# A change to a kernel

A Trainium2 kernel in raw Bass. Each change is traced through the code before it is run; then its result is given, and at the end why.

## The inputs

From the reference program:

~~~python
kernel_name = 'mk_adaln_ffn_d1_seqx_r4_1ecc4f'
~~~

The reference program's inputs, by name, type and shape:

~~~text
x: float32 [8, 256, 1024]
itok_B_2_6: int32 [8]
L0_cond_W_gate: float32 [2752, 1024]
L0_cond_W_up: float32 [2752, 1024]
L0_cond_W_down: float32 [1024, 2752]
L0_cond_A_gate: float32 [1, 16, 16, 1024]
L0_cond_B_gate: float32 [1, 16, 2752, 16]
L0_cond_A_up: float32 [1, 16, 16, 1024]
L0_cond_B_up: float32 [1, 16, 2752, 16]
L0_cond_A_down: float32 [1, 16, 16, 2752]
L0_cond_B_down: float32 [1, 16, 1024, 16]
L0_ffn_W_gate: float32 [1024, 8]
L0_ffn_b_gate: float32 [8]
L0_ffn_W_e: float32 [8, 1024, 1024]
L0_ffn_b_e: float32 [8, 1024]
~~~

## The kernel

This version passes the check below. Parts that the changes do not touch are left out, as marked.

~~~python
from contextlib import ExitStack
import concourse.bass as bass
from concourse import mybir
F32 = mybir.dt.float32
F32R = mybir.dt.float32r
BF16 = mybir.dt.bfloat16
I32 = mybir.dt.int32
U32 = mybir.dt.uint32
ALU = mybir.AluOpType
ACT = mybir.ActivationFunctionType
AX = mybir.AxisListType
T = 2048
H = 1024
F = 2752
NG = 4
NC = 22
# ... lines 17 to 24 stand in the diff
         (0, 6): S2 + 17, (0, 7): S2 + 18, (1, 0): S2 + 19, (1, 1): S2 + 20, (1, 2): S2 + 21}
class Jobs:
    def __init__(self):
        self.jobs = []
    def add(self, key, fn, *args):
        self.jobs.append((key, len(self.jobs), fn, args))
    def run(self, eng):
        for _, _, fn, args in sorted(self.jobs, key=lambda j: j[:2]):
# ... lines 33 to 37 left out
def unit_down(g, h, j):
    return g * NU + S2 + 11 * h + j
# ... lines 40 to 54 left out
def build(nc, xp, xn, wp, agu, bgu, bdn, itok, wgt, wgb, bg, we, be, cst_f, cst_i, ident_d, ut_d, out):
    pieces = piece_list()
    at = {p: i for i, p in enumerate(pieces)}
    LT = [(12 + t, h, t % 2) for h in range(2) for t in range(4)]
    LT_AT = {(q, h): m for m, (q, h, _) in enumerate(LT)}
    NP = len(pieces)
    ctx = ExitStack()
    with ctx:
        def sb(name, shape, dt):
            return ctx.enter_context(nc.sbuf_tensor(name, shape, dt))
        def sem(name):
            return ctx.enter_context(nc.semaphore(name))
# ... lines 67 to 70 left out
        RN = LO + 2 * LA
        R = sb("R", [128, RN], F32R)
        ring = sb("ring", [128, RW * 2048], F32R)
        TT = sb("TT", [96, 3, 512], F32R)
        raw = sb("raw", [128, RW, 1024], F32)
        AB = sb("AB", [128, 2240], F32)
        braw = AB[0:96, 0:1024].rearrange("p (a n) -> p a n", a=2)
        araw = AB[:, 1024:2240].rearrange("p (a n) -> p a n", a=2)
        ybuf = sb("ybuf", [128, 4, 1024], F32)
        sbuf2 = sb("sbuf2", [128, 4, 512], F32)
        ytp = sb("ytp", [128, 1024], F32)
        ident = sb("ident", [128, 128], F32)
        ut = sb("ut", [128, 256], BF16)
        cf = sb("cf", [128, 352], F32)
        ci = sb("ci", [128, 32], F32)
        wg_s = sb("wg_s", [128, 8, 8], F32)
        bg_s = sb("bg_s", [128, 8], F32)
        Lp = sb("Lp", [128, 2, 4, 8], F32)
        Lg = sb("Lg", [128, 16, 8], F32)
        mx = sb("mx", [128, 16, 8], F32)
        mi = sb("mi", [128, 16, 8], U32)
        lorai = sb("lorai", [128, 8], I32)
        loraf = sb("loraf", [128, 8], F32)
# ... lines 94 to 102 stand in the diff
        PS = ctx.enter_context(nc.psum_tensor("PS", [128, 8, 512], F32))
        def x_t(part, k):
            return R[:, XO + part * 4096 + k * 512: XO + part * 4096 + (k + 1) * 512]
        def act_t(c, part):
            o = AO + c * 1024 + part * 512
            return R[:, o:o + 512]
        def b_t(slot):
            return R[0:96, BO + slot * 512: BO + (slot + 1) * 512]
        def a_t(b):
            return R[:, LO + b * LA: LO + (b + 1) * LA]
        def ring_t(n, part):
            o = (n % RW) * 2048 + part * 1024
            return ring[:, o:o + 1024]
# ... lines 116 to 118 left out
        s_w0, s_w0h, s_w0l = sem("s_w0"), sem("s_w0h"), sem("s_w0l")
        s_c = sem("s_c")
        s_cb = sem("s_cb")
        s_init = sem("s_init")
        s_idx = sem("s_idx")
        s_raw = [sem(f"s_raw{i}") for i in range(RW)]
        s_hi, s_lo = sem("s_hi"), sem("s_lo")
        s_pe = sem("s_pe")
        s_silu, s_a, s_ah = sem("s_silu"), sem("s_a"), sem("s_ah")
        s_act, s_u21 = sem("s_act"), sem("s_u21")
        s_braw = [sem("s_braw0"), sem("s_braw1")]
        s_bh, s_bl = sem("s_bh"), sem("s_bl")
        s_ar, s_lh, s_ll = sem("s_ar"), sem("s_lh"), sem("s_ll")
# ... lines 132 to 138 stand in the diff
        s_x0 = sem("s_x0")
# ... lines 140 to 145 stand in the diff
        s_bias, s_zc, s_ba = sem("s_bias"), sem("s_zc"), sem("s_ba")
        s_gd = [sem(f"s_gd{i}") for i in range(3)]
        s_tp, s_tc, s_tlo = sem("s_tp"), sem("s_tc"), sem("s_tlo")
        s_blk, s_zr, s_sc = sem("s_blk"), sem("s_zr"), sem("s_sc")
# ... lines 150 to 159 stand in the diff
        block = ctx.enter_context(nc.Block())
        def logit_unit(o):
            return 2 * (o // 3)
        @block.sync
        def _(sp):
            def load(i):
                kind, a, b = pieces[i]
                if i >= RW:
                    sp.wait_ge(s_lo, i - RW + 1)
                if kind == "x":
                    src = xp[a * 4 + b]
                elif kind == "w":
                    src = wp[b]
                else:
                    src = we[a, b]
                sp.dma_start(raw[:, i % RW, :], src).then_inc(s_raw[i % RW], 16)
# ... lines 176 to 179 left out
                return "w", g + 1, logit_unit(4 * (s - 2) + 3) + 7
            def load_wb(n):
                if n >= 2:
                    sp.wait_ge(s_lm, 4 * (n - 1))
                sp.dma_start(ytp[:, (n % 2) * 512:(n % 2) * 512 + 512],
# ... lines 185 to 195 stand in the diff
                             be[ex].partition_broadcast(128)).then_inc(s_bias, 16)
            sp.dma_start(raw[:, 0, 0:512], wp[0][:, 0:512]).then_inc(s_w0, 16)
            load(1)
            sp.dma_start(raw[:, 0, 512:1024], wp[0][:, 512:1024]).then_inc(s_raw[0], 16)
            sp.dma_start(lorai[:, :], itok.partition_broadcast(128)).then_inc(s_c, 16)
            sp.dma_start(ci[:, :], cst_i).then_inc(s_c, 16)
            load(2)
            for dst, src in ((ident[:, :], ident_d), (ut[:, :], ut_d), (cf[:, :], cst_f), (wg_s[:, :, :], wgt),
                             (bg_s[:, :], bg.partition_broadcast(128))):
                sp.dma_start(dst, src).then_inc(s_cb, 16)
# ... lines 206 to 217 left out
        def ioa(ap):
            return bass.IndirectOffsetOnAxis(ap=ap, axis=0)
        def gather_a(e, g):
            if g == 0:
                e.wait_ge(s_idx, 3)
            else:
                e.wait_ge(s_ll, 2 * g)
            for b in range(2):
                e.indirect_dma_start(out=araw[:, b, :], out_offset=None, in_=agu,
                                     in_offset=ioa(idx_a[:, 2 * g + b:2 * g + b + 1])).then_inc(s_ar, 16)
        def gather_b(e, g, i):
# ... lines 229 to 231 left out
            if i < NC:
                for b in range(2):
                    e.indirect_dma_start(out=braw[:, n % 2, b * 256:(b + 1) * 256], out_offset=None, in_=bgu,
                                         in_offset=ioa(idx_b[0:96, 2 * g + b, i:i + 1])).then_inc(s_braw[n % 2], 16)
            else:
                h, b = divmod(i - NC, 2)
                e.indirect_dma_start(out=braw[:, n % 2, :], out_offset=None, in_=bdn,
                                     in_offset=ioa(idx_d[0:96, 2 * g + b, h:h + 1])).then_inc(s_braw[n % 2], 16)
        def braw_value(n):
            return 16 * sum(2 if m % 26 < NC else 1 for m in range(n % 2, n + 1, 2))
        def b_use(g, i):
            if i < NC:
                return unit_up(g, i)
            return unit_down(g, (i - NC) // 2, 10)
        def store_y(e, g, h, t0, t1):
            e.wait_ge(s_ya, 4 * g + 2 * h + (t1 + 1) // 2)
# ... lines 248 to 254 stand in the diff
                e.dma_start(out[T:T + 128, :], xn[0:128, :]).then_inc(s_x0, 16)
        for g in range(NG):
            pool.add(g * NU - 30, gather_a, g)
            for i in range(26):
                n = g * 26 + i
                p2 = n - 2
                pool.add(b_use(p2 // 26, p2 % 26) - 6 if n >= 2 else -20, gather_b, g, i)
            pool.add(g * NU + 10, lambda e, g=g: (e.wait_ge(s_pe, g * NU + 6), copy_x(e, g)))
            pool.add(g * NU + NU - 11, store_y, g, 0, 0, 4)
            if g < NG - 1:
                pool.add(g * NU + NU - 0.5, store_y, g, 1, 0, 4)
# ... lines 266 to 302 stand in the diff
        act = Jobs()
        dve = Jobs()
        def arrived(e, i):
            e.wait_ge(s_raw[i % RW], 16 * (i // RW + 1))
        def piece_dst(i, part):
# ... lines 308 to 317 left out
        def split_hi(e, i):
            kind, a, b = pieces[i]
            if i == 0:
                e.wait_ge(s_w0, 16)
                e.activation(ring_t(0, 0)[:, 0:512], raw[:, 0, 0:512], ACT.Copy).then_inc(s_w0h, 1)
                return
            if i == 1:
                arrived(e, 1)
                e.activation(piece_dst(1, 0), raw[:, 1, :], ACT.Copy).then_inc(s_w0h, 1)
                arrived(e, 0)
                e.activation(ring_t(0, 0)[:, 512:1024], raw[:, 0, 512:1024], ACT.Copy).then_inc(s_hi, 2)
# ... lines 329 to 338 left out
            e.activation(piece_dst(i, 0), raw[:, i % RW, :], ACT.Copy).then_inc(s_hi, 1)
        def split_lo(e, i):
            if i == 0:
                e.wait_ge(s_w0h, 1)
                e.tensor_tensor(ring_t(0, 1)[:, 0:512], raw[:, 0, 0:512], ring_t(0, 0)[:, 0:512],
                                ALU.subtract).then_inc(s_w0l, 1)
                return
            if i == 1:
                e.wait_ge(s_w0h, 2)
                e.tensor_tensor(piece_dst(1, 1), raw[:, 1, :], piece_dst(1, 0), ALU.subtract).then_inc(s_w0l, 1)
                e.wait_ge(s_hi, 2)
                e.tensor_tensor(ring_t(0, 1)[:, 512:1024], raw[:, 0, 512:1024], ring_t(0, 0)[:, 512:1024],
                                ALU.subtract).then_inc(s_lo, 2)
                return
            e.wait_ge(s_hi, i + 1)
            e.tensor_tensor(piece_dst(i, 1), raw[:, i % RW, :], piece_dst(i, 0), ALU.subtract).then_inc(s_lo, 1)
# ... lines 355 to 367 left out
        def a_hi(e, g):
            e.wait_ge(s_ar, 32 * (g + 1))
            e.wait_ge(s_init, 1)
            e.wait_ge(s_ba, 1)
            if g:
                e.wait_ge(s_pe, unit_down(g - 1, 0, 1) + 1)
            for b in range(2):
                e.activation(grp(a_t(b), 0), araw[:, b, :].rearrange("p (q m) -> p q m", m=16),
                             ACT.Copy).then_inc(s_lh, 1)
        def a_lo(e, g):
            for b in range(2):
                e.wait_ge(s_lh, 2 * g + b + 1)
                e.tensor_tensor(grp(a_t(b), 16), araw[:, b, :].rearrange("p (q m) -> p q m", m=16),
                                grp(a_t(b), 0), ALU.subtract).then_inc(s_ll, 1)
        def b_hi(e, n):
# ... lines 383 to 385 left out
            e.activation(b_t(n % 2), braw[:, n % 2, :], ACT.Copy).then_inc(s_bh, 1)
        def b_lo(e, n):
            e.wait_ge(s_bh, n + 1)
            m = b_t(n % 2)[32:64, :]
            e.tensor_tensor(m, braw[32:64, n % 2, :], m, ALU.subtract).then_inc(s_bl, 1)
# ... lines 391 to 396 left out
        def t_lo(e, g):
            e.wait_ge(s_th, 6 * g + 4)
            for q in range(2):
                e.scalar_tensor_tensor(out=TT[64:96, q, :], in0=PS[32 * q:32 * q + 32, 2, :], scalar=0.5,
                                       in1=TT[0:32, q, :], op0=ALU.mult, op1=ALU.subtract).then_inc(s_tl, 1)
        def td_hi(e, g):
            e.wait_ge(s_t, 2 * g + 2)
            for r in range(2):
                e.activation(TT[32 * r:32 * r + 32, 2, :], PS[0:32, 4, :], ACT.Copy, scale=0.5).then_inc(s_th, 1)
        def td_lo(e, g):
            e.wait_ge(s_th, 6 * g + 6)
            e.scalar_tensor_tensor(out=TT[64:96, 2, :], in0=PS[0:32, 4, :], scalar=0.5, in1=TT[0:32, 2, :],
                                   op0=ALU.mult, op1=ALU.subtract).then_inc(s_tl, 1)
        def silu(e, g, c):
# ... lines 411 to 414 left out
            bank = 2 * (c % 2)
            if c < NC - 1:
                e.activation(sbuf2[:, c % 2, :], PS[:, bank, :], ACT.Silu).then_inc(s_silu, 1)
            else:
                e.wait_ge(s_act, n)
                e.activation(sbuf2[0:64, c % 2, :], PS[0:64, bank, :], ACT.Silu).then_inc(s_silu, 1)
                e.activation(sbuf2[0:64, 2, :], PS[64:128, bank, :], ACT.Copy).then_inc(s_u21, 1)
        def gated(e, g, c):
            n = g * NC + c
            e.wait_ge(s_silu, n + 1)
            if n >= 2:
                e.wait_ge(s_act, n - 1)
            if c < NC - 1:
                e.wait_ge(s_pe, unit_up(g, c) + 1)
                e.tensor_tensor(sbuf2[:, 2 + c % 2, :], sbuf2[:, c % 2, :], PS[:, 2 * (c % 2) + 1, :],
                                ALU.mult).then_inc(s_a, 1)
            else:
                e.wait_ge(s_u21, g + 1)
                e.tensor_tensor(sbuf2[0:64, 2 + c % 2, :], sbuf2[0:64, c % 2, :], sbuf2[0:64, 2, :],
                                ALU.mult).then_inc(s_a, 1)
        def act_hi(e, g, c):
# ... lines 436 to 438 left out
            e.activation(act_t(c, 0)[0:p, :], sbuf2[0:p, 2 + c % 2, :], ACT.Copy).then_inc(s_ah, 1)
        def act_lo(e, g, c):
# ... lines 441 to 446 left out
            e.tensor_tensor(dst, sbuf2[0:p, 2 + c % 2, :], act_t(c, 0)[0:p, :], ALU.subtract).then_inc(s_act, 1)
        def y_out(e, g, h, tt, s):
            if tt < 3:
                e.wait_ge(s_z, g * 6 + h * 3 + tt + 1)
            else:
                e.wait_ge(s_pe, unit_down(g, h, 10) + 1)
            if g and h == 0:
                e.wait_ge(s_yst, 32 * g)
                e.wait_ge(s_lm, 64 * g)
            dst = ybuf[:, tt, h * 512:(h + 1) * 512]
            if s is s_ya:
                e.activation(dst, PS[:, 4 * h + tt, :], ACT.Copy).then_inc(s, 1)
            else:
                e.tensor_copy(dst, PS[:, 4 * h + tt, :]).then_inc(s, 1)
        def lt_copy(e, m):
            q, h, slot = LT[m]
            e.wait_ge(s_lt, m + 1)
            if m >= 2:
                e.wait_ge(s_lg, m - 1)
            e.activation(ytp[:, slot * 512:(slot + 1) * 512], PS[:, slot, :], ACT.Copy).then_inc(s_lc, 1)
# ... lines 467 to 475 left out
        def choice(e, g):
            e.wait_ge(s_L, 4 * (g + 1) if g < NG - 1 else 18)
            ts = slice(4 * g, 4 * g + 4)
            ids = mi[:, ts, 0:2].rearrange("p t (s o) -> p s t o", o=1)
            e.tensor_tensor(oh[:, :, ts, :], io8.rearrange("p (a b e) -> p a b e", a=1, b=1).to_broadcast([128, 2, 4, 8]),
                            ids.to_broadcast([128, 2, 4, 8]), ALU.is_equal).then_inc(s_oe, 1)
            e.wait_ge(s_oe, g + 1)
            e.tensor_tensor(msk[:, ts, :], oh[:, 0, ts, :], oh[:, 1, ts, :], ALU.add).then_inc(s_m, 1)
        def l_step(e, g, o):
# ... lines 485 to 494 left out
            e.tensor_tensor_reduce(out=PS[:, 5 + n % 3, :], in0=ybuf[:, tt, h * 512:(h + 1) * 512],
                                   in1=ytp[:, (s % 2) * 512:(s % 2) * 512 + 512], scale=1.0, scalar=0.0,
                                   op0=ALU.mult, op1=ALU.add, accum_out=Lp[:, h, tt, x:x + 1]).then_inc(s_lm, 1)
# ... lines 498 to 542 left out
        for q in range(12, 16):
            act.add(unit_down(NG - 1, 1, q - 11) + 0.06, lt_copy, LT_AT[q, 0])
            act.add(unit_down(NG - 1, 1, 10) + 0.2, lt_copy, LT_AT[q, 1])
            if q % 2:
                dve.add(unit_down(NG - 1, 1, 10) + 0.3, l_add, q - 1)
# ... lines 548 to 558 stand in the diff
                e.wait_ge(s_blk, b)
            tp = PS[:, 2 * (b % 2):2 * (b % 2) + 2, :].rearrange("p a n -> p (a n)")
            e.wait_ge(s_tlo, b)
            e.activation(ytp[:, :], tp, ACT.Copy)
            e.activation(ring_t(b % 2, 0), tp, ACT.Copy).then_inc(s_tc, 1)
        def blk_out(e, b):
            e.wait_ge(s_blk, b + 2)
            if b >= 2:
                e.wait_ge(s_sc, 16 * (b - 1))
            z = PS[:, 4 + 2 * (b % 2):6 + 2 * (b % 2), :]
            y = sbuf2[:, 2 * (b % 2):2 * (b % 2) + 2, :]
            e.activation(y, z, ACT.Copy).then_inc(s_zc, 1)
            e.wait_ge(s_ba, b + 2)
# ... lines 572 to 578 stand in the diff
            elif b < NB:
                with e.If(used > b):
                    fn(*args)
        @block.gpsimd
        def _(e):
            e.memset(R[:, LO:LO + LA].bitcast(F32), 0.0).then_inc(s_init, 1)
# ... lines 585 to 609 stand in the diff
                n[0] += 1
                ins.then_inc(s_v, 1)
                e.wait_ge(s_v, n[0])
            return link
        def adapter_rows(e):
            link = linker(e, 0)
            e.wait_ge(s_c, 32)
            link(e.tensor_copy(loraf[:, :], lorai[:, :]))
            link(e.scalar_tensor_tensor(out=idx_a[:, :], in0=loraf[:, :], scalar=128.0,
                                        in1=ci[:, 24:25].to_broadcast([128, 8]), op0=ALU.mult, op1=ALU.add))
            l3 = loraf[:, :].rearrange("p (b o) -> p b o", o=1)
            link(e.scalar_tensor_tensor(out=idx_b[:, :, :], in0=l3.to_broadcast([128, 8, NC]), scalar=352.0,
                                        in1=cB.rearrange("p (o c) -> p o c", o=1).to_broadcast([128, 8, NC]),
                                        op0=ALU.mult, op1=ALU.add))
            e.scalar_tensor_tensor(out=idx_d[:, :, :], in0=l3.to_broadcast([128, 8, 2]), scalar=32.0,
# ... lines 625 to 643 stand in the diff
                                 tri.rearrange("p (e j) -> p e j", j=8), ALU.mult))
            link(e.tensor_reduce(RT[:, 392:408], cmp2, AX.X, ALU.add))
# ... lines 646 to 651 stand in the diff
            with nc.allow_low_precision(reason="whole numbers under 2^13"):
                link(e.tensor_reduce(posi[:, 0, :].rearrange("p (s t) -> p s t", s=2), at_row, AX.X, ALU.add))
# ... lines 654 to 694 stand in the diff
                    i = at[("e", ex, k)]
                    arrived(e, i)
                    link(e.tensor_copy(s_w_t(ex, k, 0), raw[:, i % RW, :]))
                    e.tensor_tensor(s_w_t(ex, k, 1), raw[:, i % RW, :], s_w_t(ex, k, 0), ALU.subtract).then_inc(s_lo, 1)
        @block.tensor
        def _(e):
            def mm3(out_, hi, lo, whi, wlo, start, stop=False):
# ... lines 702 to 704 left out
            def lora_in(g):
                e.wait_ge(s_ll, 2 * g + 2)
# ... lines 707 to 722 left out
            def first(g, c, q):
                n = g * NU + 2 * c + q
                bank = 2 * (c % 2) + q
                m0 = g * NC + c
                e.wait_ge(*((s_w0l, 1) if n == 0 else (s_lo, at[("w", g, 2 * c + q)] + 1)))
# ... lines 728 to 738 left out
                for k in range(8):
# ... lines 740 to 742 left out
                    elif c == 0 and q == 0 and k % 2 == 0:
                        e.wait_ge(s_lo, at[("x", g, k // 2)] + 1)
# ... lines 745 to 747 left out
                if c == NC - 1:
                    lora_out(g, c, bank, 0, False)
                    lora_out(g, c, bank, 1, True).then_inc(s_pe, 1)
# ... lines 751 to 756 left out
                else:
                    lora_out(g, c, bank, q, True).then_inc(s_pe, 1)
            def lora_down_in(g, c):
                e.wait_ge(s_act, g * NC + c + 1)
                if c == 0 and g:
                    e.wait_ge(s_ya, 4 * g)
                for part in range(2 if c < NC - 1 else 1):
                    for b in range(2):
                        m = e.matmul(PS[:, 4, b * 256:(b + 1) * 256], a_t(b)[:, (16 + c) * 32:(16 + c) * 32 + 128],
                                     act_t(c, part)[:, b * 256:(b + 1) * 256],
                                     start=(c == 0 and part == 0 and b == 0), stop=(c == NC - 1),
                                     skip_group_check=True)
                if c == NC - 1:
                    m.then_inc(s_t, 1)
            def down(g, h, j):
                n = unit_down(g, h, j)
                e.wait_ge(s_lo, at[("w", g, n - g * NU)] + 1)
                e.wait_ge(s_act, g * NC + 2 * j + 2 if h == 0 else g * NC + NC)
                if j == 0 and h == 0:
                    e.wait_ge(s_a, g * NC + NC - 1)
                if j == 0 and h == 1:
# ... lines 778 to 783 stand in the diff
                    o = PS[:, 4 * h + tt, :]
                    ts = slice(tt * 128, (tt + 1) * 128)
                    whi, wlo = (x[:, cc * 512:(cc + 1) * 512] for x in w)
                    if c < NC - 1:
                        return mm3(o, act_t(c, 0)[:, ts], act_t(c, 1)[:, ts], whi, wlo, start=(c == 0))
# ... lines 789 to 799 left out
                e.wait_ge(s_bl, g * 26 + NC + 2 * h + 2)
# ... lines 801 to 811 left out
            def logit_turn(m):
# ... lines 813 to 822 left out
                i.then_inc(s_lt, 1)
            def logit_sum(m):
# ... lines 825 to 827 left out
                for k in range(4):
                    i = e.matmul(PS[:, 2 + (q - 12) // 2, col:col + 8],
                                 ytp[:, slot * 512 + k * 128:slot * 512 + (k + 1) * 128], wg_s[:, 4 * h + k, :],
                                 start=(k == 0 and h == 0 and q % 2 == 0), stop=(k == 3 and h == 1),
                                 skip_group_check=True)
                i.then_inc(s_lg, 1)
            for g in range(NG):
                for c in range(NC):
                    first(g, c, 0)
                    if c < NC - 1:
                        first(g, c, 1)
                    if c:
                        lora_down_in(g, c - 1)
                for h in range(2):
                    for j in range(11):
# ... lines 843 to 848 stand in the diff
                            if 2 <= j <= 5:
                                logit_sum(LT_AT[10 + j, 0])
            last = [LT_AT[12 + t, 1] for t in range(4)]
            logit_turn(last[2])
            logit_sum(last[1])
# ... lines 854 to 900 stand in the diff
                    e.wait_ge(s_tc, b + 1)
                    e.wait_ge(s_tlo, b + 1)
                e.wait_ge(s_lo, ready)
                if b >= 2:
                    e.wait_ge(s_zc, b - 1)
                def products(ks):
                    for k in ks:
                        kk = slice(k * 128, (k + 1) * 128)
# ... lines 909 to 915 stand in the diff
                if b < 31:
                    turn(b + 1)
# ... lines 918 to 924 stand in the diff
def tables():
    import numpy as np
    p = np.arange(128)
# ... lines 928 to 934 stand in the diff
    cf[:, 144:208] = (e[None, :] < e[:, None]).reshape(-1)
    cf[:, 208:336] = np.arange(128)
    cf[:, 336] = 2049 + p
    ci = np.zeros((128, 32), np.float32)
    ci[:, 0:22] = ((p % 16) * 22)[:, None] + np.arange(22)
    ci[:, 22:24] = ((p % 16) * 2)[:, None] + np.arange(2)
    ci[:, 24] = p
    ut = np.concatenate([(p[:, None] < p[None, :]), np.ones((128, 128), bool)], 1)
    return cf, ci, np.eye(128, dtype=np.float32), ut
def kernel(**inputs):
# ... lines 945 to 967 left out
    bgt, but, bdt = (A["L0_cond_B_" + n][0].transpose(0, 2, 1) for n in ("gate", "up", "down"))
    z = np.zeros((16, 16, 64), np.float32)
    bgt = np.concatenate([bgt, z], 2).reshape(16, 16, 22, 1, 128)
    but = np.concatenate([but[:, :, :2688], z, but[:, :, 2688:]], 2).reshape(16, 16, 22, 1, 128)
# ... lines 972 to 976 left out
    cf, ci, ident, ut = tables()
# ... lines 978 to 990 left out
~~~

## The check

Each version is built for the chip and then run in the instruction-level simulator with its race detector on. The run must end, and the outputs must be finite and agree with the reference within bounds. A version can fail by a data race, a semaphore race, a deadlock, NaN or inf, wrong values, a read of memory that it has not written, or a refusal by the build. The simulator fills memory that was never written with NaN and refuses most reads of bytes that still belong to an earlier tile. The race detector takes semaphore waits and drains, with what follows from them, as order. Queue order serves between TensorE's matmuls and transposes, except in the row-tile case below; on another engine it does not order a compute instruction's write after an earlier compute instruction's read, whatever the distance. It also counts as data races, when nothing orders them, two engines on one PSUM bank and 32-partition quadrant, reads included; two matmuls from different row tiles of one tiling mode into one bank and quadrant; and two Pool instructions in which different Q7 cores both read or both write the same 16 partitions, the cores being counted from each operand's start partition. A wait on an engine's compute instruction covers its earlier compute instructions. Most reads of SBUF or PSUM bytes last written under another tensor's name are refused, padding included.

## Change 1, to the kernel above

~~~diff
--- before.py
+++ after.py
@@ -17,8 +17,8 @@
 NU = 65
 S2 = 43
 NE = 8
-NB = 39
-NBP = 40
+ET = 12
+NB = 41
 RW = 3
 XAT = [S2 + 4, S2 + 7, S2 + 10, S2 + 13]
 EARLY = {(0, 0): S2 + 3, (0, 1): S2 + 5, (0, 2): S2 + 7, (0, 3): S2 + 9, (0, 4): S2 + 15, (0, 5): S2 + 16,
@@ -94,9 +94,9 @@
         idx_a = sb("idx_a", [128, 8], U32)
         idx_b = sb("idx_b", [128, 8, NC], U32)
         idx_d = sb("idx_d", [128, 8, 2], U32)
-        gidx = sb("gidx", [128, NBP], U32)
-        sidx = sb("sidx", [128, NBP], U32)
-        meta = sb("meta", [128, 128], I32)
+        gidx = sb("gidx", [128, NB], U32)
+        sidx = sb("sidx", [128, NB], U32)
+        meta = sb("meta", [128, 136], I32)
         msk = sb("msk", [128, 16, 8], BF16)
         oh = sb("oh", [128, 2, 16, 8], BF16)
         posi = sb("posi", [128, 3, 32], U32)
@@ -132,7 +132,7 @@
         s_t, s_th, s_tl = sem("s_t"), sem("s_th"), sem("s_tl")
         s_z = sem("s_z")
         s_ya, s_yd = sem("s_ya"), sem("s_yd")
-        s_yst = sem("s_yst")
+        s_yst, s_y0, s_y1 = sem("s_yst"), sem("s_y0"), sem("s_y1")
         s_lt, s_lc, s_lg, s_L = sem("s_lt"), sem("s_lc"), sem("s_lg"), sem("s_L")
         s_wb = [sem("s_wb0"), sem("s_wb1")]
         s_lm = sem("s_lm")
@@ -140,6 +140,8 @@
         s_v = sem("s_v")
         s_m = sem("s_m")
         s_rk = sem("s_rk")
+        s_ep, s_er, s_ee = sem("s_ep"), sem("s_er"), sem("s_ee")
+        s_ge = [sem("s_ge0"), sem("s_ge1")]
         s_oe, s_pos, s_ob = sem("s_oe"), sem("s_pos"), sem("s_ob")
         s_f, s_f0, s_f1 = sem("s_f"), sem("s_f0"), sem("s_f1")
         s_oh, s_pm, s_meta = sem("s_oh"), sem("s_pm"), sem("s_meta")
@@ -150,10 +152,10 @@
         y_d = nc.dram_tensor("y_scratch", (T, H), F32).ap()
         tok1 = cf[:, 0:16]
         io8 = cf[:, 16:24]
-        io40 = cf[:, 24:64]
         thr = cf[:, 64:80]
         tri = cf[:, 80:208]
         io128 = cf[:, 208:336]
+        io_b = io128[:, 0:NB]
         dump = cf[:, 336:337]
         cB = ci[:, 0:22]
         cD = ci[:, 22:24]
@@ -185,11 +187,12 @@
                              wgb[n % 16].partition_broadcast(128)).then_inc(s_wb[n % 2], 16)
             def load_bias(ex):
                 if ex < 2:
+                    sp.wait_ge(s_ee, 2)
                     sp.wait_ge(s_ll, 2 * NG)
                     sp.wait_ge(s_bl, 26 * NG)
                 else:
                     sp.wait_ge(s_meta, 1)
-                    sp.wait_ge(s_ba, sp.value_load(meta[0:1, 118 + ex:119 + ex], min_val=1, max_val=NB + 1))
+                    sp.wait_ge(s_ba, sp.value_load(meta[0:1, 3 * NB + ex - 2:3 * NB + ex - 1], min_val=1, max_val=NB + 1))
                 if ex:
                     sp.wait_ge(s_bias, 16 * ex)
                 sp.dma_start(AB[:, (ex % 2) * 1024:(ex % 2) * 1024 + 1024],
@@ -248,7 +251,7 @@
             e.wait_ge(s_yd, 4 * g + 2 * h + t1 // 2)
             cols = slice(h * 512, (h + 1) * 512)
             e.dma_start(y_d[g * 512 + t0 * 128:g * 512 + t1 * 128, cols].rearrange("(t p) n -> p t n", p=128),
-                        ybuf[:, t0:t1, cols]).then_inc(s_yst, 16)
+                        ybuf[:, t0:t1, cols]).then_inc(s_yst if t1 - t0 == 4 else s_y1 if t0 else s_y0, 16)
         def copy_x(e, g):
             e.dma_start(out[g * 512:(g + 1) * 512, :], xn[g * 512:(g + 1) * 512, :]).then_inc(s_x0, 16)
             if g == 0:
@@ -266,37 +269,53 @@
             else:
                 for t in range(4):
                     pool.add(g * NU + NU - 0.5, store_y, g, 1, t, t + 1)
-        OB = ring[:, 0:1280].rearrange("p (s t b) -> p s t b", s=2, b=NBP)
-        OR = ring[:, 1280:1280 + 4096].rearrange("p (q r) -> p q r", r=128)
+        flat = ybuf[:, :, :].rearrange("p a n -> p (a n)")
+        RT = flat[:, 0:672]
+        OR = flat[:, 672:2720].bitcast(BF16).rearrange("p (q r) -> p q r", r=128)
+        OB = flat[:, 2720:2720 + 32 * NB].bitcast(BF16).rearrange("p (s t a b) -> p s t a b", s=2, t=16, a=2)
         def block_hots(e):
             for s in range(2):
                 e.wait_ge(s_pos, s + 1)
-                e.tensor_tensor(OB[:, s], OB[:, s], tok1.rearrange("p (t b) -> p t b", b=1)
-                                .to_broadcast([128, 16, NBP]), ALU.mult).then_inc(s_ob, 1)
+                e.tensor_tensor(OB[:, s, :, 1], OB[:, s, :, 0], tok1[:, 0:1].rearrange("p (t b) -> p t b", b=1)
+                                .to_broadcast([128, 16, NB]), ALU.mult).then_inc(s_ob, 1)
+                e.wait_ge(s_ob, 2 * s + 1)
+                e.tensor_tensor(OB[:, s, :, 0], OB[:, s, :, 0], thr.rearrange("p (t b) -> p t b", b=1)
+                                .to_broadcast([128, 16, NB]), ALU.mult).then_inc(s_ob, 1)
         def gather_y(e, b):
-            if b == 0:
-                e.wait_ge(s_yst, 16 * (2 * NG + 3))
+            if b < 2:
+                e.wait_ge(s_ee, 2)
+                e.wait_ge(s_act, NG * NC)
+                e.wait_ge(s_yst, 16 * 2 * (NG - 1))
+                e.indirect_dma_start(out=early_y(b), out_offset=None, in_=y_d[0:128 * ET, :],
+                                     in_offset=ioa(gidx[:, b:b + 1])).then_inc(s_ge[b], 16)
+                return
+            if b == 2:
                 e.wait_ge(s_pm, 2)
-                e.wait_ge(s_x0, 16 * (NG + 1))
-                e.wait_ge(s_lt, 8)
-            if b >= 3:
+            if b >= 5:
                 e.wait_ge(s_tp, b - 2)
             e.indirect_dma_start(out=ybuf[:, b % 3, :], out_offset=None, in_=y_d,
                                  in_offset=ioa(gidx[:, b:b + 1])).then_inc(s_gd[b % 3], 16)
+        def early_y(b):
+            return sbuf2[:, 2 * b:2 * b + 2, :].rearrange("p a n -> p (a n)")
+        pool.add(unit_down(NG - 1, 0, 5), lambda e: (gather_y(e, 0), gather_y(e, 1)))
         def y_lo(e, b):
             e.wait_ge(s_tc, b + 1)
             e.tensor_tensor(ring_t(b % 2, 1), ytp[:, :], ring_t(b % 2, 0), ALU.subtract).then_inc(s_tlo, 1)
         def add_bias(e, b):
-            side = e.value_load(meta[0:1, b:b + 1], min_val=0, max_val=1)
-            ready = e.value_load(meta[0:1, 80 + b:81 + b], min_val=16, max_val=16 * NE)
+            side, ready = 0, 16
+            if b >= 2:
+                side = e.value_load(meta[0:1, b:b + 1], min_val=0, max_val=1)
+                ready = e.value_load(meta[0:1, 2 * NB + b:2 * NB + b + 1], min_val=16, max_val=16 * NE)
             e.wait_ge(s_zc, b + 1)
             e.wait_ge(s_bias, ready)
             z = sbuf2[:, 2 * (b % 2):2 * (b % 2) + 2, :].rearrange("p a n -> p (a n)")
-            e.tensor_tensor(z, z, AB[:, bass.ds(e.snap(side * 1024), 1024)], ALU.add).then_inc(s_ba, 1)
+            e.tensor_tensor(z, z, AB[:, bass.ds(e.snap(side * 1024), 1024)] if b >= 2 else AB[:, 0:1024], ALU.add).then_inc(s_ba, 1)
         def scatter(e, b):
             e.wait_ge(s_zr, b + 1)
             if b:
                 e.wait_ge(s_sc, 16 * b)
+            else:
+                e.wait_ge(s_x0, 16 * (NG + 1))
             e.indirect_dma_start(out=out, out_offset=ioa(sidx[:, b:b + 1]),
                                  in_=sbuf2[:, 2 * (b % 2):2 * (b % 2) + 2, :].rearrange("p a n -> p (a n)"),
                                  in_offset=None, compute_op=ALU.add).then_inc(s_sc, 16)
@@ -548,11 +567,10 @@
         dve.add(unit_down(NG - 1, 1, 10) + 0.31, choice, NG - 1)
         def blk_hi(e, b):
             if b == 0:
-                e.wait_ge(s_pm, 2)
                 e.wait_ge(s_f, 1)
-                e.activation(ring_t(0, 0)[:, 0:512], PS[:, 0, :], ACT.Copy).then_inc(s_f0, 1)
+                e.activation(ring_t(0, 0)[:, 0:512], PS[:, 6, :], ACT.Copy).then_inc(s_f0, 1)
                 e.wait_ge(s_tp, 1)
-                e.activation(ring_t(0, 0)[:, 512:1024], PS[:, 1, :], ACT.Copy).then_inc(s_tc, 1)
+                e.activation(ring_t(0, 0)[:, 512:1024], PS[:, 7, :], ACT.Copy).then_inc(s_tc, 1)
                 return
             e.wait_ge(s_tp, b + 1)
             if b >= 2:
@@ -572,7 +590,7 @@
             e.activation(y, y, ACT.Relu, scale=0.5).then_inc(s_zr, 1)
         def blocks_in_use(e):
             e.wait_ge(s_meta, 1)
-            return e.value_load(meta[0:1, 127:128], min_val=32, max_val=NB)
+            return e.value_load(meta[0:1, 3 * NB + 7:3 * NB + 8], min_val=32, max_val=NB)
         def when(e, used, b, fn, *args):
             if b < 32:
                 fn(*args)
@@ -585,25 +603,30 @@
             e.memset(R[:, LO + LA:RN].bitcast(F32), 0.0).then_inc(s_ba, 1)
             pool.run(e)
             block_hots(e)
+            y_lo(e, 1)
+            add_bias(e, 0)
+            scatter(e, 0)
+            for b in range(2, 4):
+                gather_y(e, b)
             used = blocks_in_use(e)
-            for b in range(3):
-                gather_y(e, b)
-            for b in range(NB):
+            for b in range(1, NB):
                 when(e, used, b + 1, y_lo, e, b + 1)
                 when(e, used, b + 3, gather_y, e, b + 3)
                 when(e, used, b, add_bias, e, b)
                 when(e, used, b, scatter, e, b)
-            e.wait_ge(s_sc, e.value_load(meta[0:1, 126:127], min_val=16 * 32, max_val=16 * NB))
+            e.wait_ge(s_sc, e.value_load(meta[0:1, 3 * NB + 6:3 * NB + 7], min_val=16 * 32, max_val=16 * NB))
         @block.scalar
         def _(e):
             act.run(e)
+            blk_hi(e, 0)
+            blk_hi(e, 1)
+            blk_out(e, 0)
             used = blocks_in_use(e)
-            for b in range(NB):
+            for b in range(2, NB):
                 when(e, used, b, blk_hi, e, b)
                 if b:
                     when(e, used, b - 1, blk_out, e, b - 1)
             when(e, used, NB - 1, blk_out, e, NB - 1)
-        RT = ytp
         def linker(e, n):
             n = [n]
             def link(ins):
@@ -625,19 +648,77 @@
                                    in1=cD.rearrange("p (o c) -> p o c", o=1).to_broadcast([128, 8, 2]),
                                    op0=ALU.mult, op1=ALU.add).then_inc(s_idx, 3)
         dve.add(-5.435, adapter_rows)
+        e_or = AB[:, 1024:1792].bitcast(BF16).rearrange("p (t r) -> p t r", r=128)
+        e_ob = AB[:, 1792:1816].bitcast(BF16).rearrange("p (t a b) -> p t a b", t=ET, a=2)
+        e_before = AB[:, 1820:1834]
+        e_rank = AB[:, 1834:1846]
+        e_pm = AB[:, 1846:1860]
+        short = loraf[:, 0:1]
+        def rows_of(e, link, pm_a, pm_b, pm, lo, hi):
+            n = hi - lo
+            link(e.tensor_copy(pm[:, 0:n], pm_a))
+            link(e.tensor_tensor(pm[:, 0:n], pm[:, 0:n], pm_b, ALU.add))
+            e.tensor_scalar(gidx[:, lo:hi], pm[:, 0:n], -1.0, 0.0, ALU.add, ALU.max)
+            link(e.tensor_scalar(pm[:, n:2 * n], pm[:, 0:n], 0.0, dump, ALU.is_equal, ALU.mult))
+            link(e.scalar_tensor_tensor(out=sidx[:, lo:hi], in0=pm[:, 0:n], scalar=-1.0, in1=pm[:, n:2 * n],
+                                        op0=ALU.add, op1=ALU.add))
+        def early_hots(e):
+            link = linker(e, 3)
+            e.wait_ge(s_ll, 2 * NG)
+            e.wait_ge(s_ep, 1)
+            link(e.memset(e_before, 0.0))
+            for t in range(ET):
+                link(e.tensor_tensor(e_before[:, t + 1:t + 2], e_before[:, t:t + 1], PS[:, 5, t:t + 1], ALU.add))
+            link(e.tensor_scalar(short, e_before[:, ET:ET + 1], -1.0, 256.0, ALU.mult, ALU.add))
+            link(e.tensor_scalar(short, short, 0.0, None, ALU.max))
+            link(e.tensor_tensor(e_rank, e_before[:, 0:ET], PS[:, 5, 16:16 + ET], ALU.add))
+            link(e.scalar_tensor_tensor(out=e_rank, in0=msk[:, 0:ET, 0], scalar=-4096.0, in1=e_rank,
+                                        op0=ALU.mult, op1=ALU.add))
+            with nc.allow_low_precision(reason="whole numbers under 2^13"):
+                link(e.tensor_scalar(posi[:, 0, 0:ET], e_rank, 4096.0, None, ALU.add))
+            e.tensor_scalar(posi[:, 1, 0:ET], posi[:, 0, 0:ET], 7, None, ALU.logical_shift_right)
+            link(e.tensor_scalar(posi[:, 2, 0:ET], posi[:, 0, 0:ET], 127, None, ALU.bitwise_and))
+            for a in range(2):
+                link(e.tensor_tensor(e_ob[:, :, a], io_b[:, 0:2].rearrange("p (o b) -> p o b", o=1).to_broadcast([128, ET, 2]),
+                                     posi[:, 1, 0:ET].rearrange("p (t o) -> p t o", o=1).to_broadcast([128, ET, 2]),
+                                     ALU.is_equal))
+            e.tensor_tensor(e_ob[:, :, 0], e_ob[:, :, 0],
+                            thr[:, 0:ET].rearrange("p (t b) -> p t b", b=1).to_broadcast([128, ET, 2]), ALU.mult)
+            link(e.tensor_tensor(e_ob[:, :, 1], e_ob[:, :, 1],
+                                 tok1[:, 0:1].rearrange("p (t b) -> p t b", b=1).to_broadcast([128, ET, 2]), ALU.mult))
+            e.tensor_tensor(e_or, io128.rearrange("p (o r) -> p o r", o=1).to_broadcast([128, ET, 128]),
+                            posi[:, 2, 0:ET].rearrange("p (t o) -> p t o", o=1).to_broadcast([128, ET, 128]),
+                            ALU.is_equal).then_inc(s_ee, 1)
+        E_LINKS = 3 + 1 + ET + 5 + 1 + 2 + 1
+        def early_rows(e):
+            e.wait_ge(s_ep, 2)
+            rows_of(e, linker(e, E_LINKS), PS[:, 5, 32:34], PS[:, 5, 34:36], e_pm, 0, 2)
+            e.tensor_copy(e_pm[:, 4:5], e_pm[:, 0:1]).then_inc(s_ee, 1)
+        dve.add(unit_down(NG - 1, 0, 1) + 0.62, early_hots)
+        dve.add(unit_down(NG - 1, 0, 4) + 0.62, early_rows)
         @block.vector
         def _(e):
             dve.run(e)
-            link = linker(e, 3)
+            link = linker(e, E_LINKS + 4)
             def bc(ap, shape):
                 return ap.to_broadcast(shape)
+            e.wait_ge(s_f0, 1)
+            e.tensor_tensor(ring_t(0, 1)[:, 0:512], PS[:, 6, :], ring_t(0, 0)[:, 0:512], ALU.subtract).then_inc(s_f1, 1)
+            e.wait_ge(s_tc, 1)
+            e.tensor_tensor(ring_t(0, 1)[:, 512:1024], PS[:, 7, :], ring_t(0, 0)[:, 512:1024],
+                            ALU.subtract).then_inc(s_tlo, 1)
             e.wait_ge(s_rk, 1)
+            e.wait_ge(s_yst, 16 * (2 * NG - 1))
+            e.wait_ge(s_y0, 16)
             rk = PS[:, 0, 0:136].rearrange("p (t e) -> p t e", e=8)
             cmp1 = RT[:, 256:384].rearrange("p (e j) -> p e j", j=16)
             cmp2 = RT[:, 256:384].rearrange("p (e j) -> p e j", j=8)
-            nb = RT[:, 384:392]
+            nb = RT[:, 660:668]
             cb, cbx = RT[:, 392:400], RT[:, 400:408]
-            link(e.tensor_tensor(cmp1, bc(rk[:, 16, :].rearrange("p (e o) -> p e o", o=1), [128, 8, 16]),
+            n_e = RT[:, 384:392]
+            e.tensor_copy(n_e[:, 1:8], rk[:, 16, 1:8])
+            link(e.tensor_tensor(n_e[:, 0:1], rk[:, 16, 0:1], short, ALU.add))
+            link(e.tensor_tensor(cmp1, bc(n_e.rearrange("p (e o) -> p e o", o=1), [128, 8, 16]),
                                  bc(thr.rearrange("p (o j) -> p o j", o=1), [128, 8, 16]), ALU.is_gt))
             link(e.tensor_reduce(nb, cmp1, AX.X, ALU.add))
             link(e.tensor_tensor(cmp2, bc(nb.rearrange("p (o j) -> p o j", o=1), [128, 16, 8]),
@@ -646,6 +727,7 @@
             R2 = RT[:, 408:536].rearrange("p (t e) -> p t e", e=8)
             link(e.scalar_tensor_tensor(out=R2, in0=bc(cbx.rearrange("p (o e) -> p o e", o=1), [128, 16, 8]),
                                         scalar=128.0, in1=rk[:, 0:16, :], op0=ALU.mult, op1=ALU.add))
+            link(e.tensor_scalar(R2[:, ET:16, 0], R2[:, ET:16, 0], short, None, ALU.add))
             at_row = RT[:, 0:256].rearrange("p (s t e) -> p s t e", s=2, e=8)
             link(e.tensor_tensor(at_row, oh[:, :, :, :], bc(R2.rearrange("p (o t) e -> p o t e", o=1), [128, 2, 16, 8]),
                                  ALU.mult))
@@ -654,41 +736,34 @@
             e.tensor_scalar(posi[:, 1, :], posi[:, 0, :], 7, None, ALU.logical_shift_right)
             link(e.tensor_scalar(posi[:, 2, :], posi[:, 0, :], 127, None, ALU.bitwise_and))
             for q in range(0, 32, 8):
+                if q == 0:
+                    e.wait_ge(s_y1, 48)
                 if q % 16 == 0:
-                    e.tensor_tensor(OB[:, q // 16], bc(io40.rearrange("p (o b) -> p o b", o=1), [128, 16, NBP]),
-                                    bc(posi[:, 1, q:q + 16].rearrange("p (t o) -> p t o", o=1), [128, 16, NBP]),
+                    e.tensor_tensor(OB[:, q // 16, :, 0], bc(io_b.rearrange("p (o b) -> p o b", o=1), [128, 16, NB]),
+                                    bc(posi[:, 1, q:q + 16].rearrange("p (t o) -> p t o", o=1), [128, 16, NB]),
                                     ALU.is_equal).then_inc(s_pos, 1)
                 e.tensor_tensor(OR[:, q:q + 8, :], bc(io128.rearrange("p (o r) -> p o r", o=1), [128, 8, 128]),
                                 bc(posi[:, 2, q:q + 8].rearrange("p (q o) -> p q o", o=1), [128, 8, 128]),
                                 ALU.is_equal).then_inc(s_oh, 1)
-            eb = RT[:, 672:712]
-            cm2 = RT[:, 0:320].rearrange("p (b e) -> p b e", e=8)
-            link(e.tensor_tensor(cm2, bc(io40.rearrange("p (b o) -> p b o", o=1), [128, NBP, 8]),
-                                 bc(cb.rearrange("p (o e) -> p o e", o=1), [128, NBP, 8]), ALU.is_ge))
+            eb = RT[:, 536:577]
+            cm2 = RT[:, 0:8 * NB].rearrange("p (b e) -> p b e", e=8)
+            link(e.tensor_tensor(cm2, bc(io_b.rearrange("p (b o) -> p b o", o=1), [128, NB, 8]),
+                                 bc(cb.rearrange("p (o e) -> p o e", o=1), [128, NB, 8]), ALU.is_ge))
             link(e.tensor_reduce(eb, cm2, AX.X, ALU.add))
             link(e.tensor_scalar(eb, eb, 7.0, None, ALU.min))
-            link(e.tensor_copy(meta[:, 80:80 + NBP], eb))
-            link(e.tensor_scalar(meta[:, 0:NBP], meta[:, 80:80 + NBP], 1, None, ALU.bitwise_and))
-            link(e.tensor_scalar(meta[:, 80:80 + NBP], eb, 16.0, 16.0, ALU.mult, ALU.add))
-            link(e.tensor_scalar(meta[:, NBP:2 * NBP], eb, 8.0, float(NP - 56), ALU.mult, ALU.add))
-            link(e.tensor_scalar(meta[:, 126:127], cb[:, 7:8], 16.0, None, ALU.mult))
-            link(e.tensor_copy(meta[:, 127:128], cb[:, 7:8]))
-            e.tensor_scalar(meta[:, 120:126], cb[:, 0:6], 1.0, None, ALU.add).then_inc(s_meta, 1)
+            link(e.tensor_copy(meta[:, 2 * NB:3 * NB], eb))
+            link(e.tensor_scalar(meta[:, 0:NB], meta[:, 2 * NB:3 * NB], 1, None, ALU.bitwise_and))
+            link(e.tensor_scalar(meta[:, 2 * NB:3 * NB], eb, 16.0, 16.0, ALU.mult, ALU.add))
+            link(e.tensor_scalar(meta[:, NB:2 * NB], eb, 8.0, float(NP - 56), ALU.mult, ALU.add))
+            link(e.tensor_scalar(meta[:, 3 * NB + 6:3 * NB + 7], cb[:, 7:8], 16.0, None, ALU.mult))
+            link(e.tensor_copy(meta[:, 3 * NB + 7:3 * NB + 8], cb[:, 7:8]))
+            e.tensor_scalar(meta[:, 3 * NB:3 * NB + 6], cb[:, 0:6], 1.0, None, ALU.add).then_inc(s_meta, 1)
             e.wait_ge(s_rk, 2)
-            pm1, isz = RT[:, 712:752], RT[:, 752:792]
-            PM = PS[:, 1, 0:NBP]
-            e.tensor_scalar(gidx[:, :], PM, -1.0, 0.0, ALU.add, ALU.max).then_inc(s_pm, 1)
-            e.tensor_scalar(pm1, PM, -1.0, None, ALU.add)
-            link(e.tensor_scalar(isz, PM, 0.0, dump, ALU.is_equal, ALU.mult))
-            e.tensor_tensor(sidx[:, :], pm1, isz, ALU.add).then_inc(s_pm, 1)
-            e.wait_ge(s_f0, 1)
-            e.tensor_tensor(ring_t(0, 1)[:, 0:512], PS[:, 0, :], ring_t(0, 0)[:, 0:512], ALU.subtract).then_inc(s_f1, 1)
-            e.wait_ge(s_tc, 1)
-            e.tensor_tensor(ring_t(0, 1)[:, 512:1024], PS[:, 1, :], ring_t(0, 0)[:, 512:1024],
-                            ALU.subtract).then_inc(s_tlo, 1)
+            rows_of(e, link, PS[:, 1, 2:NB], PS[:, 1, NB + 2:2 * NB], RT[:, 577:655], 2, NB)
+            e.tensor_copy(RT[:, 656:657], RT[:, 577:578]).then_inc(s_pm, 2)
             for ex in range(1, NE):
                 if ex >= 2:
-                    e.wait_ge(s_blk, e.value_load(meta[0:1, 118 + ex:119 + ex], min_val=1, max_val=NB + 1))
+                    e.wait_ge(s_blk, e.value_load(meta[0:1, 3 * NB + ex - 2:3 * NB + ex - 1], min_val=1, max_val=NB + 1))
                 for k in range(8):
                     if (ex, k) in EARLY:
                         continue
@@ -778,6 +853,8 @@
                     e.wait_ge(s_tl, 3 * g + 3)
                     if g:
                         e.wait_ge(s_lm, 64 * g)
+                    if g == NG - 1:
+                        e.wait_ge(s_ee, 2)
                 w = [ring_t(n, 0), ring_t(n, 1)]
                 def part(tt, cc):
                     c = 2 * j + cc
@@ -843,6 +920,17 @@
                         down(g, h, j)
                         if h == 0 and j == 0:
                             lora_down_in(g, NC - 1)
+                        if g == NG - 1 and h == 0 and j == 1:
+                            e.wait_ge(s_m, NG - 1)
+                            e.matmul(PS[:, 5, 0:ET], ut[:, 128:256], msk[:, 0:ET, 0], start=True, stop=True)
+                            e.matmul(PS[:, 5, 16:16 + ET], ut[:, 0:128], msk[:, 0:ET, 0],
+                                     start=True, stop=True).then_inc(s_ep, 1)
+                        if g == NG - 1 and h == 0 and j == 4:
+                            e.wait_ge(s_ee, 1)
+                            for t in range(ET):
+                                m = e.matmul(PS[:, 5, 32:36], e_or[:, t, :], e_ob[:, t].rearrange("p a b -> p (a b)"),
+                                             start=(t == 0), stop=(t == ET - 1))
+                            m.then_inc(s_ep, 1)
                         if g == NG - 1 and h == 1:
                             if 1 <= j <= 4:
                                 logit_turn(LT_AT[11 + j, 0])
@@ -854,47 +942,49 @@
             logit_turn(last[3])
             logit_sum(last[2])
             logit_sum(last[3])
-            def keep_warm(n):
-                for _ in range(n):
-                    e.matmul(PS[:, 5, 0:256], ut[:, 0:128], ut[:, :], start=True, stop=True)
-            keep_warm(12)
-            e.wait_ge(s_m, 4)
-            rk = PS[:, 0, 0:136].rearrange("p (t e) -> p t e", e=8)
-            for t in range(16):
-                n_ = 16 - t
-                e.matmul(rk[:, t + 1:17, :], ut[:, 128:256],
-                         msk[:, t:t + 1, :].to_broadcast([128, n_, 8]), start=(t == 0), stop=False,
-                         skip_group_check=True)
-            e.matmul(rk[:, 0:16, :], ut[:, 0:128], msk[:, :, :], start=False, stop=True,
-                     skip_group_check=True).then_inc(s_rk, 1)
-            keep_warm(50)
-            for q in range(32):
-                if q % 16 == 0:
-                    e.wait_ge(s_ob, q // 16 + 1)
-                if q % 8 == 0:
-                    e.wait_ge(s_oh, q // 8 + 1)
-                m = e.matmul(PS[:, 1, 0:NBP], OR[:, q, :], OB[:, q // 16, q % 16, :], start=(q == 0), stop=(q == 31))
-            m.then_inc(s_rk, 1)
             def turn(b):
-                e.wait_ge(s_gd[b % 3], 16 * (b // 3 + 1))
-                if b >= 2:
+                if b < 2:
+                    e.wait_ge(s_ge[b], 16)
+                    src = early_y(b)
+                else:
+                    e.wait_ge(s_gd[b % 3], 16 * ((b - 2) // 3 + 1))
                     e.wait_ge(s_tc, b - 1)
+                    src = ybuf[:, b % 3, :]
+                bank = 2 * (b % 2) if b else 6
                 for k in range(8):
-                    m = e.transpose(PS[:, 2 * (b % 2) + k // 4, (k % 4) * 128:(k % 4 + 1) * 128],
-                                    ybuf[:, b % 3, k * 128:(k + 1) * 128], ident[:, :])
+                    m = e.transpose(PS[:, bank + k // 4, (k % 4) * 128:(k % 4 + 1) * 128],
+                                    src[:, k * 128:(k + 1) * 128], ident[:, :])
                     if b == 0 and k == 0:
                         m.then_inc(s_blk, 1)
                     if b == 0 and k == 3:
                         m.then_inc(s_f, 1)
                 m.then_inc(s_tp, 1)
-            used = blocks_in_use(e)
-            keep_warm(35)
-            turn(0)
-            keep_warm(8)
+            def ranks():
+                e.wait_ge(s_m, 4)
+                rk = PS[:, 0, 0:136].rearrange("p (t e) -> p t e", e=8)
+                for t in range(16):
+                    n_ = 16 - t
+                    e.matmul(rk[:, t + 1:17, :], ut[:, 128:256],
+                             msk[:, t:t + 1, :].to_broadcast([128, n_, 8]), start=(t == 0), stop=False,
+                             skip_group_check=True)
+                e.matmul(rk[:, 0:16, :], ut[:, 0:128], msk[:, :, :], start=False, stop=True,
+                         skip_group_check=True).then_inc(s_rk, 1)
+            def table():
+                for q in range(32):
+                    if q % 16 == 0:
+                        e.wait_ge(s_ob, q // 8 + 2)
+                    if q % 8 == 0:
+                        e.wait_ge(s_oh, q // 8 + 1)
+                    m = e.matmul(PS[:, 1, 0:2 * NB], OR[:, q, :], OB[:, q // 16, q % 16].rearrange("p a b -> p (a b)"),
+                                 start=(q == 0), stop=(q == 31))
+                m.then_inc(s_rk, 1)
             def one(b):
-                side = e.value_load(meta[0:1, b:b + 1], min_val=0, max_val=1)
-                ready = e.value_load(meta[0:1, NBP + b:NBP + b + 1], min_val=NP - 56, max_val=NP)
-                off = e.snap(side * 16384)
+                if b >= 2:
+                    side = e.value_load(meta[0:1, b:b + 1], min_val=0, max_val=1)
+                    ready = e.value_load(meta[0:1, NB + b:NB + b + 1], min_val=NP - 56, max_val=NP)
+                    off = e.snap(side * 16384)
+                else:
+                    off, ready = 0, at["e", 0, 7] + 1
                 if b == 0:
                     e.wait_ge(s_f1, 1)
                 else:
@@ -909,7 +999,11 @@
                         hi, lo = ring_t(b % 2, 0)[:, kk], ring_t(b % 2, 1)[:, kk]
                         for n in range(2):
                             o = PS[:, 4 + 2 * (b % 2) + n, :]
-                            w = [R[:, bass.ds(off + (k * 2048 + p * 1024 + n * 512), 512)] for p in range(2)]
+                            w0 = k * 2048 + n * 512
+                            if b < 2:
+                                w = [R[:, w0 + p * 1024:w0 + p * 1024 + 512] for p in range(2)]
+                            else:
+                                w = [R[:, bass.ds(off + (w0 + p * 1024), 512)] for p in range(2)]
                             m = mm3(o, hi, lo, w[0], w[1], start=(k == 0), stop=(k == 7))
                     return m
                 products(range(4))
@@ -918,7 +1012,13 @@
                 if b == 0:
                     e.wait_ge(s_tlo, 1)
                 products(range(4, 8)).then_inc(s_blk, 1)
-            for b in range(NB):
+            turn(0)
+            ranks()
+            one(0)
+            table()
+            one(1)
+            used = blocks_in_use(e)
+            for b in range(2, NB):
                 if b >= 31:
                     when(e, used, b + 1, turn, b + 1)
                 when(e, used, b, one, b)
@@ -928,7 +1028,6 @@
     cf = np.zeros((128, 352), np.float32)
     cf[:, 0:16] = 128 * np.arange(16) + p[:, None] + 1
     cf[:, 16:24] = np.arange(8)
-    cf[:, 24:64] = np.arange(40)
     cf[:, 64:80] = 128 * np.arange(16)
     e = np.arange(8)
     cf[:, 80:144] = (e[None, :] <= e[:, None]).reshape(-1)
~~~

### Trace

1. Hunks in order.
- Constants: NBP goes, ET=12, NB=41.
- gidx/sidx are 41 wide, meta 136.
- New semaphores: s_y0, s_y1, s_ep, s_er, s_ee, s_ge[2].
- io_b replaces io40.
- load_bias waits on s_ee; meta columns move.
- store_y picks among three semaphores.
- RT, OR, OB move into ybuf; OB gets an a-dimension in BF16.
- gather_y, add_bias: blocks 0 and 1 are special (in gather_y: sbuf2, s_ge); scatter: block 0 waits on s_x0.
- blk_hi(0) reads banks 6, 7.
- Pool and ACT tails are unrolled.
- early_hots/early_rows use AB[:,1024:1860], loraf, posi and bank 5.
- The DVE tail is reordered, with n_e and short.
- PE: early matmuls in bank 5; keep_warm is removed; order is turn(0), ranks, one(0), table, one(1).

2. Are the s_v link counts right? adapter_rows makes 3 links. early_hots makes memset 1, loop 12, short/short/rank/mask/posi 5, posi2 1, two e_ob compares and one e_ob product, total 25 = E_LINKS. rows_of makes 4, and the tail starts at E_LINKS+4. They agree.

3. Sizes. e_or takes 768 words = 12·128 bf16. e_ob takes 24 words = 12·2·2 bf16. e_pm uses columns 0:5 of 14. In flat, OR takes 2048 words = 32·128 bf16, and OB takes 1312 words = 2·16·2·41 bf16, ending at 4032 of 4096. RT: eb 536:577, pm 577:655 = 2·39, copy at 656, nb 660:668, all under 672. cm2 0:328 misses n_e (384) and cb (392). meta's last column is 130 of 136. The declared sizes of gidx, sidx and meta grow by 40 bytes.

4. Do the early counts meet complete masks? PE waits `s_m, NG - 1` = 3, so tiles 0..11. Is bank 5 free then? The DVE l_steps of group 2 write banks 5..7. choice(2) needs s_L 12, hence their sums, so s_m 3 covers them. The second start=True clears bits only; columns 0:12 keep their data, as the Trainium skill says on PSUM. DVE reads after s_ep 1. PE writes columns 32:36 after s_ee 1. down(3,1,0) waits s_ee 2 before reusing bank 5. Ordered both ways.

5. Could DVE block PE? early_hots has key 195+43+1+0.62 = 239.62 and needs PE past down(3,0,1), unit 239, and choice(2). The key of choice(2) is in lines left out; logit_unit(63)=42 puts the l_steps near 237, so it has to fall in the next couple of units. This cannot be settled from the printed lines. early_rows, 242.62, needs down(3,0,4), unit 242, with no Pool result from key 243 or later. Pool's last gather_b (n=103) has key 248-6 = 242, before 243.

6. AB reuse: the first write follows s_ll 8, which implies both araw readers of group 3 finished. load_bias(1) writes 1024:2048 after s_ee 2, and that follows PE's e_or reads through s_ep 2. short lives in loraf, whose last old read (s_idx 3) precedes gather_a and so s_ll.

7. Values. A masked token gets its rank; an unmasked one gets rank+4096, whose shift by 7 is at least 32 and matches no early block. The a=0 columns carry 128t and a=1 carry p+1, both exact in bf16 (up to 1920 and 128). Output columns 32:34 plus 34:36 give token+1. An empty slot gives 0, so gidx 0 and sidx 2048+p, unique per partition.

8. Does the final table agree with the early one? short = max(256-count, 0). n_e[0] adds short, and `R2[:, ET:16, 0]` adds it for tiles 12..15. With count 200, short is 56 and the first late token lands at 256. With count 300, short is 0 and ranks 256.. go to block 2. n_e[0] is always at least 256, so blocks 0 and 1 belong to expert 0 with side 0 and bias 16. Worst block total: floor((4096+256+8·127)/128) = 41 = NB.

9. Early gathers: s_yst counts six four-tile stores = 96 before the group 3 store (key 249), which Pool issues later. `y_d[0:128 * ET, :]` excludes rows group 3 writes. sbuf2's last readers are covered by s_act 88. Later gathers need every store: DVE waits s_yst 112, s_y0 16, s_y1 48 ahead of s_pm, and b=2 waits s_pm 2.

10. ybuf as scratch: RT is in tile 0, written after s_rk 1, s_yst 112 and s_y0 16. OR and OB wait for s_y1 48 at q=0. PE's logit reads precede s_rk. gather 2 hits tile 2, inside OR/OB; s_pm 2 follows s_rk 2, so the table matmuls are finished. gather 3 hits RT, whose last read carries s_pm.

11. Banks: turn(0) writes 6 and 7 after logit_turn(last[2]) and logit_turn(last[3]), whose source ybuf tiles 2 and 3 are copies out of those banks; their waits are in lines left out, but they must have them to read the data. DVE reads 6 and 7 before s_f1 and s_tlo 1, which one(0) waits for ahead of one(1) writing 6 and 7. ranks uses bank 0 and turn(1) banks 2, 3 after s_m 4. one(0) uses 4, 5; table uses 1. turn(2) writes 0 and 1 after s_gd[2], hence s_pm 2, after both DVE readers.

12. Tail by hand.
- PE does turn(0), ranks, and one(0) with turn(1) on s_ge[1]=16.
- ACT does hi(0), hi(1) (s_tp 2, s_tlo 1), out(0) (s_blk 2).
- DVE does lo(0), then s_rk 1, hots, meta, s_rk 2.
- Pool does block_hots (s_pos 1, 2; s_ob reaches 4), y_lo(1), add_bias(0), scatter(0), gathers 2 and 3.
- PE's table waits s_ob 2 then 4, and its s_rk 2 feeds s_pm.
- one(1) needs s_tlo 2 from y_lo(1); its turn(2) needs gather 2. No cycle.

Slot counts: b=2 gives s_gd[2] 16, b=5 gives 32, b=40 gives s_gd[1] 16·13. gather b waits s_tp b-2, right for reuse after three.

13. Semaphore ambiguity on s_tlo: Pool's y_lo(1) needs s_tc 2, whose ACT instruction waited s_tlo 1, so DVE's increment comes first. s_ob in block_hots waits 1, then 3, each on Pool's own prior write.

14. Operands: rows_of copies one PSUM half before adding the other, so no instruction has two PSUM inputs. Pool touches only SBUF. ut and cf at the early matmuls rest on s_m, since choice reads cf; the exact s_cb wait is in lines left out.

15. Weighing: no printed line yields a fault. The riskiest new access is gather 2 and 3 into ybuf over OR, OB and RT, closed by `e.wait_ge(s_pm, 2)` behind `e.wait_ge(s_rk, 2)`. The residual risk is the job key of choice(2) against 239.62, which would be a deadlock. The forecast is a pass.

Verdict before the run: it passes the check (chance of passing: 77 in 100).

### Result

The version passed the check.

## Why change 1 passed

A near version failed with a data race:

~~~text
RaceCondition: Single-core race (core 0)
WRITE(ybuf) without proper synchronization with prior op WRITE(ybuf) which is DVE instruction #1074, but this WRITE is only synchronized with DVE instructions through #1071.
Prior Instruction I-7551 : DVE TensorCopy wait:S[s_y0]>=16 out=[dt.float32@ybuf_set+384:[[4096, 128], [1, 8]]] in=[dt.float32@PS_set+128:[[4096, 128], [1, 8]]] 
Current Instruction I-7552 : DVE TensorTensor out=[dt.float32@ybuf_set+384:[[4096, 128], [1, 1]]] in=[dt.float32@PS_set+128:[[4096, 128], [1, 1]], dt.float32@loraf_set:[[8, 128], [1, 1]]] op=AluOpType.add  update:S[s_v]++1
~~~

From that version to this one:

~~~diff
--- before.py
+++ after.py
@@ -717,5 +717,5 @@
             cb, cbx = RT[:, 392:400], RT[:, 400:408]
             n_e = RT[:, 384:392]
-            e.tensor_copy(n_e, rk[:, 16, :])
+            e.tensor_copy(n_e[:, 1:8], rk[:, 16, 1:8])
             link(e.tensor_tensor(n_e[:, 0:1], rk[:, 16, 0:1], short, ALU.add))
             link(e.tensor_tensor(cmp1, bc(n_e.rearrange("p (e o) -> p e o", o=1), [128, 8, 16]),
~~~

The easiest place to break is the DVE tail, where two instructions in a row build `n_e` in ybuf. `e.tensor_copy(n_e[:, 1:8], rk[:, 16, 1:8])` has no `link`, so nothing waits for it before the next instruction writes `n_e[:, 0:1]`. The order is not needed, because the copy covers columns 1 to 7 and the add only column 0.

The near version copied all eight columns with `e.tensor_copy(n_e, rk[:, 16, :])`. Its message names that copy, #1074, writing 8 elements at `ybuf_set+384`. The next TensorTensor writes 1 element at the same offset and is synchronized only through #1071. Had the copy landed last, column 0 would have lost `short`.

The later read of all eight columns by `cmp1` is safe. It follows the `link` on the add, and the check states that a wait on an engine's compute instruction covers its earlier compute instructions.

The deciding rule comes from the message: two DVE writes of the same bytes need a wait or an explicit drain between them, and issue order does not serve. The Trainium skill's Vector engine page says only that the DRAIN does not make a same-engine read after a write safe. It does not settle two writes. Whether the near version would go wrong on a chip is not run.

The trace in hindsight. The trace reached the pass without examining the pair that mattered. Step 8 checks the values of `short` and `n_e[0]`. Step 10 orders RT against stores and gathers. None compares the unlinked copy's columns with those of the add after it. The forecast therefore rested on the wider ordering in steps 9 to 13.

The recounts hold: 3 + 22 = 25 links, OB ending at 4032, 41 blocks at most, and 16·13 on `s_gd[1]`. Step 5 (the key of `choice(2)`), step 11 (the waits in `logit_turn`) and step 14 (the `s_cb` wait) rested on left-out lines. The pass settles step 5's deadlock doubt for the simulator.

To carry over. When a whole-row copy on the Vector engine is followed by an update of one column of that row, check that the two outputs are disjoint or that a wait or an explicit drain stands between them; check also that a wait on the later one, or an explicit drain, precedes the first read of the row.
